# A change to a kernel

A Trainium2 kernel in Tile for eight cores. Each change is traced through the code before it is run; then its result is given, and at the end why.

## The inputs

From the reference program:

~~~python
kernel_name = 'mk_adj_resnorm_d2_adj_r2_9432c3'
~~~

The reference program's inputs, by name, type and shape, before any split over the cores:

~~~text
x: bfloat16 [5120, 64]
adj: bfloat16 [5120, 5120]
L0_gnn_W_u: bfloat16 [64, 64]
L0_gnn_diag_u: bfloat16 [2048]
L0_gnn_par_u: bfloat16 [2]
L0_gnn_W_i: bfloat16 [64, 64]
L0_gnn_diag_i: bfloat16 [3072]
L0_gnn_par_i: bfloat16 [2]
L0_gnn_ln_gamma: bfloat16 [64]
L0_gnn_ln_beta: bfloat16 [64]
L1_gnn_W: bfloat16 [64, 64]
L1_gnn_b: bfloat16 [64]
~~~

## The kernel

This version passes the check below.

~~~python
from concourse import bass, mybir
BF = mybir.dt.bfloat16
F32 = mybir.dt.float32
ALU = mybir.AluOpType
ACTF = mybir.ActivationFunctionType
ENG = mybir.EngineType
AX = mybir.AxisListType
SHARD = ("core_a", "core_b", "hbm")
GROUPS = [list(range(8))]
EPS = 1e-5
PIECES = ((0, 1), (2, 3), (4,))
G1 = 384
def input_shard_spec():
    return {"x": (SHARD, None), "adj": (None, SHARD)}
def cols(ap, a):
    return ap[:, a:512:4] if a < 4 else ap[:, 512:640]
def kernel(tc, ins, outs):
    nc = tc.nc
    V, S, T, P, Y = nc.vector, nc.scalar, nc.tensor, nc.gpsimd, nc.sync
    out = outs[0]
    adj = ins["adj"]
    with (
        tc.sbuf_pool(name="big", bufs=1) as big,
        tc.sbuf_pool(name="work", bufs=1) as wk,
        tc.psum_pool(name="ps", bufs=1) as ps,
    ):
        A = big.tile([128, 40, 640], BF, name="A")
        AT = big.tile([128, 5, 40, 128], BF, name="AT")
        eall = big.tile([128, 8, 5 * 65], BF, name="eall")
        recv = [big.tile([128, 8, len(pc) * 64], BF, name=f"recv{i}") for i, pc in enumerate(PIECES)]
        zall = [big.tile([128, 8, len(pc) * 64], BF, name=f"zall{i}") for i, pc in enumerate(PIECES)]
        gath = big.tile([128, 8, 320], BF, name="gath")
        def bank(n, shape, dt, name):
            return ps.tile(shape, dt, name=name, tag=f"b{n}")
        xb = wk.tile([128, 5, 64], BF, name="xb")
        d40 = wk.tile([40, 128], BF, name="d40")
        wui = wk.tile([128, 2, 64], BF, name="wui")
        par = wk.tile([128, 4], BF, name="par")
        gd = wk.tile([128, 2, 128], BF, name="gd")
        bb = wk.tile([128, 64], BF, name="bb")
        w1 = wk.tile([128, 128], BF, name="w1")
        def load(g, lo, hi):
            r0 = 640 * g
            Y.dma_start(
                out=A[:, 5 * g : 5 * g + 4, lo:hi],
                in_=adj[r0 : r0 + 512, lo:hi].rearrange("(p a) c -> p a c", a=4),
            )
            Y.dma_start(out=A[:, 5 * g + 4, lo:hi], in_=adj[r0 + 512 : r0 + 640, lo:hi])
        manual = tc.manual_schedule(engines={ENG.PE, ENG.DVE, ENG.Activation, ENG.SP, ENG.Pool})
        manual.__enter__()
        Y.dma_start(out=xb[:, 0:4, :], in_=ins["x"][0:512, :].rearrange("(p a) f -> p a f", a=4))
        S.dma_start(out=d40[0:16, :], in_=ins["L0_gnn_diag_u"][:].rearrange("(r p) -> r p", p=128))
        Y.dma_start(out=xb[:, 4, :], in_=ins["x"][512:640, :])
        S.dma_start(out=d40[16:40, :], in_=ins["L0_gnn_diag_i"][:].rearrange("(r p) -> r p", p=128))
        for g in range(3):
            load(g, 0, G1)
        S.preload_act_table(ACTF.Sqrt)
        P.memset(w1[:], 0.0)
        idx = wk.tile([128, 136], BF, name="idx")
        P.memset(idx[:], 1.0)
        P.affine_select(idx[:], idx[:], pattern=[[1, 136]], base=-8, channel_multiplier=-1,
                        compare_op=ALU.is_equal, fill=0.0)
        ident = idx[:, 8:136]
        for r in range(2):
            P.dma_start(out=wui[64 * r : 64 * r + 64, 0, :], in_=ins["L0_gnn_W_u"][:, :])
            P.dma_start(out=wui[64 * r : 64 * r + 64, 1, :], in_=ins["L0_gnn_W_i"][:, :])
        P.dma_start(out=par[:, 0:2], in_=ins["L0_gnn_par_u"][:].partition_broadcast(128))
        P.dma_start(out=par[:, 2:4], in_=ins["L0_gnn_par_i"][:].partition_broadcast(128))
        idd = wk.tile([40, 2, 40], BF, name="idd")
        P.memset(idd[:], 0.0)
        P.tensor_copy(idd[0:16, 0, :], ident[0:16, 0:40])
        P.tensor_tensor(idd[:, 1, :], ident[0:40, 0:40], idd[:, 0, :], ALU.subtract)
        for r in range(2):
            P.dma_start(out=w1[64 * r : 64 * r + 64, 64 * r : 64 * r + 64], in_=ins["L1_gnn_W"][:, :])
        for i, n in enumerate(("L0_gnn_ln_gamma", "L0_gnn_ln_beta")):
            P.dma_start(out=gd[:, i, 0:64], in_=ins[n][:].partition_broadcast(128))
        P.dma_start(out=bb[:], in_=ins["L1_gnn_b"][:].partition_broadcast(128))
        epsc = wk.tile([128, 1], F32, name="epsc")
        P.memset(epsc[:], EPS)
        cb = wk.tile([128, 128], BF, name="cb")
        om = wk.tile([128, 2], BF, name="om")
        P.memset(cb[:], 0.0)
        P.memset(cb[0:64, 0:64], -1.0 / 64)
        P.memset(cb[64:128, 64:128], -1.0 / 64)
        P.tensor_tensor(cb[:], cb[:], ident, ALU.add)
        P.memset(om[:], 0.0)
        P.memset(om[0:64, 0:1], 1.0)
        P.memset(om[64:128, 1:2], 1.0)
        vpid = nc.vector.partition_id()
        np_ = len(PIECES)
        with tc.collective(
            replica_groups=GROUPS,
            shared_outs=[eall[:], *[r[:] for r in recv], *[z[:] for z in zall], gath[:]],
            sems=3 + 2 * np_,
        ) as cc:
            sem_e, sem_g, sem_h, sem_z = cc.sems[0], cc.sems[1:3], cc.sems[3 : 3 + np_], cc.sems[3 + np_ : 3 + 2 * np_]
            xm = wk.tile([128, 5], F32, name="xm")
            V.tensor_reduce(xm[:], xb[:], AX.X, ALU.add)
            V.tensor_scalar(xm[:], xm[:], 1.0 / 64, None, ALU.mult)
            xc = wk.tile([128, 5, 64], F32, name="xc")
            V.tensor_tensor(xc[:], xb[:], xm[:].unsqueeze(2).to_broadcast([128, 5, 64]), ALU.subtract)
            eown = wk.tile([128, 5, 65], BF, name="eown")
            V.memset(eown[:, :, 64:65], 1.0)
            pxx = bank(2, [128, 3, 128], BF, "pxx")
            for q in range(3):
                n = 128 if q < 2 else 64
                T.transpose(pxx[0:n, q, :], xb[:].rearrange("p a f -> p (a f)")[:, 128 * q : 128 * q + n], ident)
            xt = wk.tile([128, 3, 128], BF, name="xt")
            V.tensor_copy(xt[:, 0:2, :], pxx[:, 0:2, :])
            V.tensor_copy(xt[0:64, 2, :], pxx[0:64, 2, :])
            wsum = wk.tile([128, 2], F32, name="wsum")
            V.tensor_reduce(wsum[:], wui[:], AX.X, ALU.add)
            V.tensor_scalar(wsum[:], wsum[:], 1.0 / 64, None, ALU.mult)
            wc = wk.tile([128, 2, 64], BF, name="wc")
            V.tensor_tensor(wc[:], wui[:], wsum[:].unsqueeze(2).to_broadcast([128, 2, 64]), ALU.subtract)
            pd = bank(0, [128, 5, 2, 8], F32, "pd")
            for a in range(4):
                for r in range(4):
                    T.matmul(pd[32 * r : 32 * r + 32, a, :, :], lhsT=d40[:, a::4], rhs=idd[:, :, r:40:5],
                             start=True, stop=True, tile_position=(0, 32 * r), skip_group_check=True)
            T.matmul(pd[:, 4, :, :], lhsT=d40[:], rhs=idd[:, :, 4:40:5], start=True, stop=True, skip_group_check=True)
            py0 = bank(1, [128, 3, 128], F32, "py0")
            py1 = bank(3, [128, 2, 128], F32, "py1")
            yw = [(py0, py1)[a % 2][:, a // 2, :] for a in range(5)]
            for a in range(5):
                r = 64 * (a % 2)
                T.matmul(yw[a], lhsT=xt[r : r + 64, a // 2, :], rhs=wc[r : r + 64, :, :].rearrange("p i f -> p (i f)"),
                         start=True, stop=True, skip_group_check=True)
            pp = wk.tile([128, 2], F32, name="pp")
            V.tensor_tensor(pp[:], par[:, 0:4:2], par[:, 1:4:2], ALU.mult)
            dloc = wk.tile([128, 2, 5], F32, name="dloc")
            for i in range(2):
                V.tensor_scalar(dloc[:, i, :].unsqueeze(2), pd[:, :, i, bass.ds(vpid, 1)], pp[:, i : i + 1], None, ALU.mult)
            for a in range(5):
                V.scalar_tensor_tensor(xc[:, a, :], yw[a][:, 0:64], dloc[:, 0, a : a + 1], xc[:, a, :], ALU.mult, ALU.add)
            for a in range(5):
                V.scalar_tensor_tensor(eown[:, a, 0:64], yw[a][:, 64:128], dloc[:, 1, a : a + 1], xc[:, a, :], ALU.mult, ALU.add)
            inc = cc.remote_dma_broadcast_einops(
                eall[:], eown[:].rearrange("p a f -> p (a f)"), remote_sem=sem_e, repeat="R p f -> S p R f"
            )
            cc.wait_inc(sem_e, inc, acquire=[eall[:]])
            gate = wk.tile([1, 64], BF, name="gate")
            Y.dma_start(out=gate[:], in_=eown[0:1, 4, 0:64])
            for g in range(3, 8):
                load(g, 0, G1)
            for g in range(8):
                load(g, G1, 640)
            pt = bank(7, [128, 400], F32, "pt")
            evac = [0]
            def copy_out(dst, src):
                evac[0] += 1
                if evac[0] % 2:
                    V.tensor_copy(dst, src)
                else:
                    S.copy(dst, src)
            rot = [0]
            def transposes(cs, js, banks):
                tp = bank(banks[rot[0] % len(banks)], [128, len(cs), len(js), 128], BF, "tp")
                rot[0] += 1
                for ji, j in enumerate(js):
                    for ci, c in enumerate(cs):
                        T.transpose(tp[:, ci, ji, :], A[:, j, 128 * c : 128 * c + 128], ident)
                copy_out(AT[:, cs[0] : cs[-1] + 1, js[0] : js[-1] + 1, :], tp[:])
            first = [True]
            def pass1(cs, k):
                for a in range(5):
                    for c in cs:
                        T.matmul(
                            pt[:, 65 * c : 65 * c + 65], lhsT=A[:, 5 * k + a, 128 * c : 128 * c + 128],
                            rhs=eall[:, k, 65 * a : 65 * a + 65],
                            start=first[0], stop=(k == 7 and a == 4), skip_group_check=True,
                        )
                        first[0] = False
            C1, C2 = [0, 1, 2], [3, 4]
            LAG = 3
            allb = [4, 5, 6, 2, 0, 1, 3]
            def params():
                P.tensor_copy(gd[:, :, 64:128], gd[:, :, 0:64])
                pg = bank(0, [128, 2, 128], BF, "pg")
                for i in range(2):
                    T.transpose(pg[:, i, :], gd[:, i, :], ident)
                gcol = wk.tile([128, 1], F32, name="gcol")
                V.tensor_copy(gcol[:], pg[:, 0, 0:1])
                bth = wk.tile([128, 128], BF, name="bth")
                V.tensor_scalar(bth[:], pg[:, 1, :], 0.5, None, ALU.mult)
                cb2 = wk.tile([128, 128], BF, name="cb2")
                P.tensor_scalar(cb2[:], cb[:], 2.0, None, ALU.mult)
                pcw = bank(1, [128, 128], F32, "pcw")
                T.matmul(pcw[:], lhsT=cb[:], rhs=w1[:], start=True, stop=True)
                cw2 = wk.tile([128, 128], BF, name="cw2")
                V.tensor_scalar(cw2[:], pcw[:], 2.0, None, ALU.mult)
                r1 = wk.tile([128, 2, 65], BF, name="r1")
                V.tensor_scalar(r1[:, :, 0:64], pcw[:].rearrange("p (a f) -> p a f", a=2), gcol[:, 0:1], None, ALU.mult)
                P.tensor_scalar(r1[:, :, 64:65], om[:].unsqueeze(2), gcol[:, 0:1], None, ALU.mult)
                r2 = wk.tile([128, 2, 2], BF, name="r2")
                P.tensor_copy(r2[:, :, 0:1], om[:].unsqueeze(2))
                P.tensor_scalar(r2[:, :, 1:2], om[:].unsqueeze(2), gcol[:, 0:1], gcol[:, 0:1], ALU.mult, ALU.mult)
                pX = bank(2, [128, 320], F32, "pX")
                pxc = bank(0, [128, 320], F32, "pxc")
                pgx = bank(3, [128, 3, 128], F32, "pgx")
                for q in range(3):
                    n = 128 if q < 2 else 64
                    for dst, rhs in ((pX, cw2), (pxc, cb2)):
                        T.matmul(dst[:, 128 * q : 128 * q + n], lhsT=xt[0:n, q, :], rhs=rhs[0:n, 0:n], start=True, stop=False)
                        T.matmul(dst[:, 128 * q : 128 * q + n], lhsT=bth[0:n, :], rhs=rhs[0:n, 0:n], start=False, stop=True)
                    T.matmul(pgx[0:n, q, :], lhsT=cb2[0:n, 0:n], rhs=xt[0:n, q, :], start=True, stop=False)
                    T.matmul(pgx[0:n, q, :], lhsT=cb2[0:n, 0:n], rhs=bth[0:n, :], start=False, stop=True)
                X = wk.tile([128, 5, 64], F32, name="X")
                S.copy(X[:].rearrange("p a f -> p (a f)"), pX[:])
                x2c = wk.tile([128, 5, 64], F32, name="x2c")
                S.copy(x2c[:].rearrange("p a f -> p (a f)"), pxc[:])
                sqx = wk.tile([128, 5, 64], F32, name="sqx")
                P.tensor_tensor(sqx[:], x2c[:], x2c[:], ALU.mult)
                gxt = wk.tile([128, 3, 128], F32, name="gxt")
                V.tensor_scalar(gxt[:, 0:2, :], pgx[:, 0:2, :], gcol[:, 0:1], None, ALU.mult)
                V.tensor_scalar(gxt[0:64, 2, :], pgx[0:64, 2, :], gcol[0:64, 0:1], None, ALU.mult)
                s5 = wk.tile([128, 5], F32, name="s5")
                V.tensor_reduce(s5[:], sqx[:], AX.X, ALU.add)
                sel = wk.tile([128, 896], BF, name="sel")
                P.memset(sel[:], 1.0)
                P.affine_select(sel[:], sel[:], pattern=[[1, 896]], base=-384, channel_multiplier=-1,
                                compare_op=ALU.is_equal, fill=0.0)
                return r1, r2, X, x2c, gxt, s5, sel
            for k in range(8):
                transposes(C1, [5 * k, 5 * k + 1], allb)
                transposes(C1, [5 * k + 2, 5 * k + 3], allb)
                transposes(C1, [5 * k + 4], allb)
                if k == 2:
                    r1, r2, X, x2c, gxt, s5, sel = params()
                if k >= LAG:
                    pass1(C1, k - LAG)
            for k in range(8 - LAG, 8):
                pass1(C1, k)
            t = wk.tile([128, 5, 64], BF, name="t")
            ptv = pt[:, 0:325].rearrange("p (c f) -> p c f", f=65)
            V.tensor_copy(t[:, 0:3, :], ptv[:, 0:3, 0:64])
            ph = [bank(a, [128, 8, 64], F32, f"ph{a}") for a in range(5)]
            opened = set()
            def pass2(a, k, cs, last):
                for c in cs:
                    T.matmul(ph[a][:, k, :], lhsT=AT[:, c, 5 * k + a, :], rhs=t[:, c, :],
                             start=(a not in opened), stop=(last and c == cs[-1]), skip_group_check=True)
                    opened.add(a)
            rot[0] = 0
            for k in range(8):
                transposes(C2, [5 * k, 5 * k + 1, 5 * k + 2], [5, 6])
                transposes(C2, [5 * k + 3, 5 * k + 4], [5, 6])
                if k >= 1:
                    pass1(C2, k - 1)
                for a in range(5):
                    pass2(a, k, C1, False)
            pass1(C2, 7)
            V.tensor_copy(t[:, 3:5, :], ptv[:, 3:5, 0:64])
            deg = wk.tile([128, 5], F32, name="deg")
            V.tensor_scalar(deg[:].unsqueeze(2), ptv[:, :, 64:65], 1.0, None, ALU.add)
            dsp = wk.tile([128, 5, 2], BF, name="dsp")
            for i, pc in enumerate(PIECES):
                nb = len(pc)
                hs = wk.tile([128, 8, nb, 64], BF, name=f"hs{i}")
                for ai, a in enumerate(pc):
                    for k in range(8):
                        pass2(a, k, C2, True)
                    if a % 2 == 0:
                        S.copy(hs[:, :, ai, :], ph[a][:])
                    else:
                        V.tensor_copy(hs[:, :, ai, :], ph[a][:])
                inc = cc.remote_dma_broadcast_einops(
                    recv[i][:], hs[:].rearrange("p k a f -> p k (a f)"), remote_sem=sem_h[i], rearrange="R p S f -> S p R f"
                )
                cc.wait_inc(sem_h[i], inc, acquire=[recv[i][:]])
            V.tensor_copy(dsp[:, :, 0], deg[:])
            V.tensor_tensor(dsp[:, :, 1], deg[:], dsp[:, :, 0], ALU.subtract)
            pdg = bank(5, [128, 4, 2], F32, "pdg")
            for a in range(4):
                for c in range(4):
                    o = 384 - 128 * c + a
                    T.matmul(pdg[:, a, :], lhsT=sel[:, o : o + 509 : 4], rhs=dsp[:, c, :],
                             start=(c == 0), stop=(c == 3), skip_group_check=True)
            degl = wk.tile([128, 5], F32, name="degl")
            V.tensor_reduce(degl[:, 0:4], pdg[:], AX.X, ALU.add)
            V.tensor_copy(degl[:, 4:5], deg[:, 4:5])
            pos = wk.tile([128, 5], F32, name="pos")
            V.tensor_scalar(pos[:], degl[:], 0.0, None, ALU.is_gt)
            dinv = wk.tile([128, 5], F32, name="dinv")
            V.tensor_scalar(dinv[:], degl[:], 1e-30, None, ALU.max)
            S.activation(dinv[:], dinv[:], ACTF.Sqrt)
            V.reciprocal(dinv[:], dinv[:])
            V.tensor_tensor(dinv[:], dinv[:], pos[:], ALU.mult)
            L = [dict() for _ in PIECES]
            def ln_a(i):
                d, pc = L[i], PIECES[i]
                n, q = 64 * len(pc), pc[0] // 2
                pht = bank((6, 5, 6)[i], [128, 128], F32, "pht")
                for s in range(8):
                    T.matmul(pht[0:n, :], lhsT=recv[i][:, s, :], rhs=ident, start=(s == 0), stop=(s == 7))
                d["sq"] = wk.tile([128, 128], BF, name=f"sq{i}")
                d["htb"] = wk.tile([128, 128], BF, name=f"htb{i}")
                d["hx"] = wk.tile([128, 128], BF, name=f"hx{i}")
                S.activation(d["sq"][0:n, :], pht[0:n, :], ACTF.Square)
                V.tensor_copy(d["htb"][0:n, :], pht[0:n, :])
                V.tensor_tensor(d["hx"][0:n, :], pht[0:n, :], gxt[0:n, q, :], ALU.mult)
            def ln_b(i):
                d, pc = L[i], PIECES[i]
                nb = len(pc)
                n, a0 = 64 * nb, pc[0]
                pst = bank((0, 1, 2)[i], [128, 2, 68], F32, "pst")
                T.matmul(pst[:, 0:nb, 65:67], lhsT=d["sq"][0:n, :], rhs=r2[0:n, 0:nb, :], start=True, stop=True, skip_group_check=True)
                T.matmul(pst[:, 0:nb, 0:65], lhsT=d["htb"][0:n, :], rhs=r1[0:n, 0:nb, :], start=False, stop=True, skip_group_check=True)
                T.matmul(pst[:, 0:nb, 67:68], lhsT=d["hx"][0:n, :], rhs=om[0:n, 0:nb].unsqueeze(2), start=False, stop=True, skip_group_check=True)
                st = d["st"] = wk.tile([128, 6, nb], F32, name=f"st{i}")
                rs1, rs2, m = st[:, 0, :], st[:, 1, :], st[:, 2, :]
                sv = pst[:, 0:nb, 64:68].rearrange("p a s -> p s a")
                S.activation(rs1, sv[:, 1, :], ACTF.Sqrt, bias=epsc[:, 0:1], scale=1.0 / 64)
                sm = d["sm"] = wk.tile([128, 4, nb], F32, name=f"sm{i}")
                V.tensor_copy(sm[:], sv)
                V.scalar_tensor_tensor(m, sm[:, 0, :], -1.0 / 64, sm[:, 0, :], ALU.mult, ALU.mult)
                V.tensor_tensor(m, m, sm[:, 2, :], ALU.add)
                V.reciprocal(rs1, rs1)
                V.tensor_tensor(m, m, rs1, ALU.mult)
                V.scalar_tensor_tensor(m, sm[:, 3, :], 2.0, m, ALU.mult, ALU.add)
                V.tensor_tensor(m, m, rs1, ALU.mult)
                V.tensor_tensor(m, m, s5[:, a0 : a0 + nb], ALU.add)
                S.activation(rs2, m, ACTF.Sqrt, bias=epsc[:, 0:1], scale=1.0 / 64)
                yv = d["yv"] = wk.tile([128, nb, 64], F32, name=f"yv{i}")
                for ai in range(nb):
                    V.scalar_tensor_tensor(yv[:, ai, :], pst[:, ai, 0:64], st[:, 0, ai : ai + 1], X[:, a0 + ai, :],
                                           ALU.mult, ALU.add)
            def ln_c(i):
                d, pc = L[i], PIECES[i]
                nb, a0 = len(pc), pc[0]
                st = d["st"]
                rs2, m = st[:, 1, :], st[:, 2, :]
                V.reciprocal(rs2, rs2)
                V.tensor_tensor(m, rs2, dinv[:, a0 : a0 + nb], ALU.mult)
                z = d["z"] = wk.tile([128, nb, 64], BF, name=f"z{i}")
                V.tensor_tensor(z[:], d["yv"][:], m.unsqueeze(2).to_broadcast([128, nb, 64]), ALU.mult)
                inc = cc.remote_dma_broadcast_einops(
                    zall[i][:], z[:].rearrange("p a f -> p (a f)"), remote_sem=sem_z[i], repeat="R p f -> S p R f"
                )
                cc.wait_inc(sem_z[i], inc, acquire=[zall[i][:]])
            def hrow(i):
                nb = len(PIECES[i])
                phr = L[i]["phr"] = bank((5, 6, 7)[i], [128, nb, 64], F32, "phr")
                for s in range(8):
                    T.matmul(phr[:], lhsT=ident, rhs=recv[i][:, s, :].rearrange("p (a f) -> p a f", f=64),
                             start=(s == 0), stop=(s == 7))
            def resid(i):
                d, pc = L[i], PIECES[i]
                nb, a0 = len(pc), pc[0]
                st, sm = d["st"], d["sm"]
                V.scalar_tensor_tensor(st[:, 3, :], sm[:, 0, :], -1.0 / 64, st[:, 0, :], ALU.mult, ALU.mult)
                hg = wk.tile([128, nb, 64], F32, name=f"hg{i}")
                V.tensor_tensor(hg[:], d["phr"][:], gd[:, 0:1, 0:64].to_broadcast([128, nb, 64]), ALU.mult)
                x1 = d["x1"] = wk.tile([128, nb, 64], F32, name=f"x1{i}")
                for ai in range(nb):
                    V.scalar_tensor_tensor(hg[:, ai, :], hg[:, ai, :], st[:, 0, ai : ai + 1], x2c[:, a0 + ai, :],
                                           ALU.mult, ALU.add)
                    V.tensor_scalar(x1[:, ai, :], hg[:, ai, :], st[:, 3, ai : ai + 1], st[:, 1, ai : ai + 1], ALU.add, ALU.mult)
            ln_a(0)
            ln_b(0)
            ln_a(1)
            ln_c(0)
            ln_b(1)
            ln_a(2)
            ln_c(1)
            ln_b(2)
            ln_c(2)
            hrow(0)
            hrow(1)
            py = [bank((3, 4, 0, 1, 2)[c], [128, 64], F32, f"py{c}") for c in range(5)]
            def own(i):
                for ai, a in enumerate(PIECES[i]):
                    T.matmul(py[a][:], lhsT=ident, rhs=L[i]["z"][:, ai, :], start=True, stop=False, skip_group_check=True)
            def pass3(i, c, k, last):
                for ai, a in enumerate(PIECES[i]):
                    T.matmul(py[c][:], lhsT=cols(A[:, 5 * k + a, :], c), rhs=zall[i][:, k, 64 * ai : 64 * ai + 64],
                             start=False, stop=(last and ai == len(PIECES[i]) - 1), skip_group_check=True)
            for i in range(np_):
                own(i)
            hrow(2)
            for i in range(np_):
                resid(i)
            for k in range(8):
                for c in range(5):
                    pass3(0, c, k, False)
            fin = wk.tile([128, 5, 64], BF, name="fin")
            fs = wk.tile([128, 4, 5], F32, name="fs")
            us = {}
            def fin_a(a):
                i = next(i for i, pc in enumerate(PIECES) if a in pc)
                u = us[a] = wk.tile([128, 64], F32, name=f"u{a}")
                V.scalar_tensor_tensor(u[:], py[a][:], dinv[:, a : a + 1], bb[:], ALU.mult, ALU.add)
                V.scalar_tensor_tensor(u[:], u[:], 0.0, L[i]["x1"][:, a - PIECES[i][0], :], ALU.max, ALU.add,
                                       accum_out=fs[:, 0, a : a + 1])
                V.tensor_scalar(fs[:, 1, a : a + 1], fs[:, 0, a : a + 1], -1.0 / 64, None, ALU.mult)
                w = wk.tile([128, 64], F32, name=f"w{a}")
                S.activation(w[:], u[:], ACTF.Square, bias=fs[:, 1, a : a + 1], accum_out=fs[:, 2, a : a + 1])
                S.activation(fs[:, 3, a : a + 1], fs[:, 2, a : a + 1], ACTF.Sqrt, bias=epsc[:, 0:1], scale=1.0 / 64)
            def fin_b(a):
                V.reciprocal(fs[:, 3, a : a + 1], fs[:, 3, a : a + 1])
                V.tensor_scalar(fin[:, a, :], us[a][:], fs[:, 1, a : a + 1], fs[:, 3, a : a + 1], ALU.add, ALU.mult)
            def gather(lo, hi, sem):
                inc = cc.remote_dma_broadcast_einops(
                    gath[:, :, 64 * lo : 64 * hi], fin[:, lo:hi, :].rearrange("p a f -> p (a f)"),
                    remote_sem=sem, repeat="R p f -> S p R f",
                )
                cc.wait_inc(sem, inc, acquire=[gath[:]])
            for c in range(5):
                for i in range(1, np_):
                    for k in range(8):
                        pass3(i, c, k, i == np_ - 1 and k == 7)
                fin_a(c)
                if c >= 1:
                    fin_b(c - 1)
            fin_b(4)
            gather(0, 3, sem_g[0])
            gather(3, 5, sem_g[1])
        ov = out[:, :].rearrange("(k n) f -> k n f", k=8)
        Y.dma_start(
            out=ov[:, 0:512, :].rearrange("k (p a) f -> p k (a f)", a=4),
            in_=gath[:, :, 0:256],
        )
        S.dma_start(out=ov[:, 512:640, :].rearrange("k p f -> p k f"), in_=gath[:, :, 256:320])
        manual.__exit__(None, None, None)
~~~

## The check

Each version is built for the chip and then run in the instruction-level simulator with its race detector on. The run must end, and the outputs must be finite and agree with the reference within bounds. A version can fail by a data race, a semaphore race, a deadlock, NaN or inf, wrong values, a read of memory that it has not written, or a refusal by the build. The simulator fills memory that was never written with NaN and refuses most reads of bytes that still belong to an earlier tile. Tile gives a tile its slot at its first write; tiles of one tag take their slots in the order in which the code first writes them, while other ready work may be reordered; a deadlock over slots is found when the kernel is built.

## Change 1, to the kernel above

~~~diff
--- before.py
+++ after.py
@@ -29,7 +29,7 @@
         eall = big.tile([128, 8, 5 * 65], BF, name="eall")
         recv = [big.tile([128, 8, len(pc) * 64], BF, name=f"recv{i}") for i, pc in enumerate(PIECES)]
         zall = [big.tile([128, 8, len(pc) * 64], BF, name=f"zall{i}") for i, pc in enumerate(PIECES)]
-        gath = big.tile([128, 8, 320], BF, name="gath")
+        gath = [big.tile([128, 8, n], BF, name=f"gath{i}") for i, n in enumerate((256, 64))]
         def bank(n, shape, dt, name):
             return ps.tile(shape, dt, name=name, tag=f"b{n}")
         xb = wk.tile([128, 5, 64], BF, name="xb")
@@ -52,24 +52,23 @@
         S.dma_start(out=d40[0:16, :], in_=ins["L0_gnn_diag_u"][:].rearrange("(r p) -> r p", p=128))
         Y.dma_start(out=xb[:, 4, :], in_=ins["x"][512:640, :])
         S.dma_start(out=d40[16:40, :], in_=ins["L0_gnn_diag_i"][:].rearrange("(r p) -> r p", p=128))
-        for g in range(3):
+        for g in range(4):
             load(g, 0, G1)
         S.preload_act_table(ACTF.Sqrt)
-        P.memset(w1[:], 0.0)
+        P.dma_start(out=wui[0:64, 0, :], in_=ins["L0_gnn_W_u"][:, :])
+        P.dma_start(out=wui[0:64, 1, :], in_=ins["L0_gnn_W_i"][:, :])
         idx = wk.tile([128, 136], BF, name="idx")
         P.memset(idx[:], 1.0)
         P.affine_select(idx[:], idx[:], pattern=[[1, 136]], base=-8, channel_multiplier=-1,
                         compare_op=ALU.is_equal, fill=0.0)
         ident = idx[:, 8:136]
-        for r in range(2):
-            P.dma_start(out=wui[64 * r : 64 * r + 64, 0, :], in_=ins["L0_gnn_W_u"][:, :])
-            P.dma_start(out=wui[64 * r : 64 * r + 64, 1, :], in_=ins["L0_gnn_W_i"][:, :])
         P.dma_start(out=par[:, 0:2], in_=ins["L0_gnn_par_u"][:].partition_broadcast(128))
         P.dma_start(out=par[:, 2:4], in_=ins["L0_gnn_par_i"][:].partition_broadcast(128))
         idd = wk.tile([40, 2, 40], BF, name="idd")
         P.memset(idd[:], 0.0)
         P.tensor_copy(idd[0:16, 0, :], ident[0:16, 0:40])
         P.tensor_tensor(idd[:, 1, :], ident[0:40, 0:40], idd[:, 0, :], ALU.subtract)
+        P.memset(w1[:], 0.0)
         for r in range(2):
             P.dma_start(out=w1[64 * r : 64 * r + 64, 64 * r : 64 * r + 64], in_=ins["L1_gnn_W"][:, :])
         for i, n in enumerate(("L0_gnn_ln_gamma", "L0_gnn_ln_beta")):
@@ -86,62 +85,69 @@
         P.memset(om[:], 0.0)
         P.memset(om[0:64, 0:1], 1.0)
         P.memset(om[64:128, 1:2], 1.0)
+        om2 = wk.tile([128, 2], BF, name="om2")
+        P.tensor_scalar(om2[:], om[:], 2.0, None, ALU.mult)
+        junk = wk.tile([128, 512], BF, name="junk")
+        V.memset(junk[:], 0.0)
+        def warm(n, b=7):
+            for _ in range(n):
+                T.matmul(bank(b, [128, 512], F32, "pj")[:], lhsT=junk[:, 0:128], rhs=junk[:], start=True, stop=True)
         vpid = nc.vector.partition_id()
         np_ = len(PIECES)
         with tc.collective(
             replica_groups=GROUPS,
-            shared_outs=[eall[:], *[r[:] for r in recv], *[z[:] for z in zall], gath[:]],
+            shared_outs=[eall[:], *[r[:] for r in recv], *[z[:] for z in zall], *[g[:] for g in gath]],
             sems=3 + 2 * np_,
         ) as cc:
             sem_e, sem_g, sem_h, sem_z = cc.sems[0], cc.sems[1:3], cc.sems[3 : 3 + np_], cc.sems[3 + np_ : 3 + 2 * np_]
+            warm(5)
+            pxx = bank(2, [64, 5, 128], BF, "pxx")
+            for a in range(5):
+                T.transpose(pxx[:, a, :], xb[:, a, :], ident)
+            xt5 = wk.tile([64, 5, 128], BF, name="xt5")
+            V.tensor_copy(xt5[:], pxx[:])
             xm = wk.tile([128, 5], F32, name="xm")
             V.tensor_reduce(xm[:], xb[:], AX.X, ALU.add)
+            wsum = wk.tile([64, 2], F32, name="wsum")
+            V.tensor_reduce(wsum[:], wui[0:64], AX.X, ALU.add)
             V.tensor_scalar(xm[:], xm[:], 1.0 / 64, None, ALU.mult)
+            V.tensor_scalar(wsum[:], wsum[:], 1.0 / 64, None, ALU.mult)
+            pp = wk.tile([128, 2], F32, name="pp")
+            V.tensor_tensor(pp[:], par[:, 0:4:2], par[:, 1:4:2], ALU.mult)
+            wc = wk.tile([64, 2, 64], BF, name="wc")
+            V.tensor_tensor(wc[:], wui[0:64], wsum[:].unsqueeze(2).to_broadcast([64, 2, 64]), ALU.subtract)
             xc = wk.tile([128, 5, 64], F32, name="xc")
             V.tensor_tensor(xc[:], xb[:], xm[:].unsqueeze(2).to_broadcast([128, 5, 64]), ALU.subtract)
             eown = wk.tile([128, 5, 65], BF, name="eown")
             V.memset(eown[:, :, 64:65], 1.0)
-            pxx = bank(2, [128, 3, 128], BF, "pxx")
-            for q in range(3):
-                n = 128 if q < 2 else 64
-                T.transpose(pxx[0:n, q, :], xb[:].rearrange("p a f -> p (a f)")[:, 128 * q : 128 * q + n], ident)
-            xt = wk.tile([128, 3, 128], BF, name="xt")
-            V.tensor_copy(xt[:, 0:2, :], pxx[:, 0:2, :])
-            V.tensor_copy(xt[0:64, 2, :], pxx[0:64, 2, :])
-            wsum = wk.tile([128, 2], F32, name="wsum")
-            V.tensor_reduce(wsum[:], wui[:], AX.X, ALU.add)
-            V.tensor_scalar(wsum[:], wsum[:], 1.0 / 64, None, ALU.mult)
-            wc = wk.tile([128, 2, 64], BF, name="wc")
-            V.tensor_tensor(wc[:], wui[:], wsum[:].unsqueeze(2).to_broadcast([128, 2, 64]), ALU.subtract)
             pd = bank(0, [128, 5, 2, 8], F32, "pd")
             for a in range(4):
                 for r in range(4):
                     T.matmul(pd[32 * r : 32 * r + 32, a, :, :], lhsT=d40[:, a::4], rhs=idd[:, :, r:40:5],
                              start=True, stop=True, tile_position=(0, 32 * r), skip_group_check=True)
             T.matmul(pd[:, 4, :, :], lhsT=d40[:], rhs=idd[:, :, 4:40:5], start=True, stop=True, skip_group_check=True)
-            py0 = bank(1, [128, 3, 128], F32, "py0")
-            py1 = bank(3, [128, 2, 128], F32, "py1")
-            yw = [(py0, py1)[a % 2][:, a // 2, :] for a in range(5)]
+            yw4 = bank(1, [128, 4, 128], F32, "yw4")
+            yw1 = bank(3, [128, 128], F32, "yw1")
+            yw = [yw4[:, 0, :], yw4[:, 1, :], yw4[:, 2, :], yw4[:, 3, :], yw1[:]]
             for a in range(5):
-                r = 64 * (a % 2)
-                T.matmul(yw[a], lhsT=xt[r : r + 64, a // 2, :], rhs=wc[r : r + 64, :, :].rearrange("p i f -> p (i f)"),
+                T.matmul(yw[a], lhsT=xt5[:, a, :], rhs=wc[:].rearrange("p i f -> p (i f)"),
                          start=True, stop=True, skip_group_check=True)
-            pp = wk.tile([128, 2], F32, name="pp")
-            V.tensor_tensor(pp[:], par[:, 0:4:2], par[:, 1:4:2], ALU.mult)
             dloc = wk.tile([128, 2, 5], F32, name="dloc")
             for i in range(2):
                 V.tensor_scalar(dloc[:, i, :].unsqueeze(2), pd[:, :, i, bass.ds(vpid, 1)], pp[:, i : i + 1], None, ALU.mult)
+            yu = wk.tile([128, 5, 64], F32, name="yu")
             for a in range(5):
-                V.scalar_tensor_tensor(xc[:, a, :], yw[a][:, 0:64], dloc[:, 0, a : a + 1], xc[:, a, :], ALU.mult, ALU.add)
+                S.activation(yu[:, a, :], yw[a][:, 0:64], ACTF.Copy, scale=dloc[:, 0, a : a + 1])
             for a in range(5):
-                V.scalar_tensor_tensor(eown[:, a, 0:64], yw[a][:, 64:128], dloc[:, 1, a : a + 1], xc[:, a, :], ALU.mult, ALU.add)
+                V.scalar_tensor_tensor(xc[:, a, :], yw[a][:, 64:128], dloc[:, 1, a : a + 1], xc[:, a, :], ALU.mult, ALU.add)
+            V.tensor_tensor(eown[:, :, 0:64], yu[:], xc[:], ALU.add)
             inc = cc.remote_dma_broadcast_einops(
                 eall[:], eown[:].rearrange("p a f -> p (a f)"), remote_sem=sem_e, repeat="R p f -> S p R f"
             )
             cc.wait_inc(sem_e, inc, acquire=[eall[:]])
             gate = wk.tile([1, 64], BF, name="gate")
             Y.dma_start(out=gate[:], in_=eown[0:1, 4, 0:64])
-            for g in range(3, 8):
+            for g in range(4, 8):
                 load(g, 0, G1)
             for g in range(8):
                 load(g, G1, 640)
@@ -195,6 +201,13 @@
                 r2 = wk.tile([128, 2, 2], BF, name="r2")
                 P.tensor_copy(r2[:, :, 0:1], om[:].unsqueeze(2))
                 P.tensor_scalar(r2[:, :, 1:2], om[:].unsqueeze(2), gcol[:, 0:1], gcol[:, 0:1], ALU.mult, ALU.mult)
+                pxp = bank(1, [128, 3, 128], BF, "pxp")
+                for q in range(3):
+                    n = 128 if q < 2 else 64
+                    T.transpose(pxp[0:n, q, :], xb[:].rearrange("p a f -> p (a f)")[:, 128 * q : 128 * q + n], ident)
+                xt = wk.tile([128, 3, 128], BF, name="xt")
+                V.tensor_copy(xt[:, 0:2, :], pxp[:, 0:2, :])
+                V.tensor_copy(xt[0:64, 2, :], pxp[0:64, 2, :])
                 pX = bank(2, [128, 320], F32, "pX")
                 pxc = bank(0, [128, 320], F32, "pxc")
                 pgx = bank(3, [128, 3, 128], F32, "pgx")
@@ -225,7 +238,8 @@
                 transposes(C1, [5 * k, 5 * k + 1], allb)
                 transposes(C1, [5 * k + 2, 5 * k + 3], allb)
                 transposes(C1, [5 * k + 4], allb)
-                if k == 2:
+                warm(1, allb[rot[0] % len(allb)])
+                if k == 1:
                     r1, r2, X, x2c, gxt, s5, sel = params()
                 if k >= LAG:
                     pass1(C1, k - LAG)
@@ -296,31 +310,30 @@
                 d["sq"] = wk.tile([128, 128], BF, name=f"sq{i}")
                 d["htb"] = wk.tile([128, 128], BF, name=f"htb{i}")
                 d["hx"] = wk.tile([128, 128], BF, name=f"hx{i}")
+                S.copy(d["htb"][0:n, :], pht[0:n, :])
                 S.activation(d["sq"][0:n, :], pht[0:n, :], ACTF.Square)
-                V.tensor_copy(d["htb"][0:n, :], pht[0:n, :])
                 V.tensor_tensor(d["hx"][0:n, :], pht[0:n, :], gxt[0:n, q, :], ALU.mult)
             def ln_b(i):
                 d, pc = L[i], PIECES[i]
                 nb = len(pc)
                 n, a0 = 64 * nb, pc[0]
                 pst = bank((0, 1, 2)[i], [128, 2, 68], F32, "pst")
-                T.matmul(pst[:, 0:nb, 65:67], lhsT=d["sq"][0:n, :], rhs=r2[0:n, 0:nb, :], start=True, stop=True, skip_group_check=True)
-                T.matmul(pst[:, 0:nb, 0:65], lhsT=d["htb"][0:n, :], rhs=r1[0:n, 0:nb, :], start=False, stop=True, skip_group_check=True)
-                T.matmul(pst[:, 0:nb, 67:68], lhsT=d["hx"][0:n, :], rhs=om[0:n, 0:nb].unsqueeze(2), start=False, stop=True, skip_group_check=True)
-                st = d["st"] = wk.tile([128, 6, nb], F32, name=f"st{i}")
-                rs1, rs2, m = st[:, 0, :], st[:, 1, :], st[:, 2, :]
-                sv = pst[:, 0:nb, 64:68].rearrange("p a s -> p s a")
-                S.activation(rs1, sv[:, 1, :], ACTF.Sqrt, bias=epsc[:, 0:1], scale=1.0 / 64)
-                sm = d["sm"] = wk.tile([128, 4, nb], F32, name=f"sm{i}")
-                V.tensor_copy(sm[:], sv)
-                V.scalar_tensor_tensor(m, sm[:, 0, :], -1.0 / 64, sm[:, 0, :], ALU.mult, ALU.mult)
-                V.tensor_tensor(m, m, sm[:, 2, :], ALU.add)
-                V.reciprocal(rs1, rs1)
-                V.tensor_tensor(m, m, rs1, ALU.mult)
-                V.scalar_tensor_tensor(m, sm[:, 3, :], 2.0, m, ALU.mult, ALU.add)
-                V.tensor_tensor(m, m, rs1, ALU.mult)
-                V.tensor_tensor(m, m, s5[:, a0 : a0 + nb], ALU.add)
-                S.activation(rs2, m, ACTF.Sqrt, bias=epsc[:, 0:1], scale=1.0 / 64)
+                T.matmul(pst[:, 0:nb, 0:65], lhsT=d["htb"][0:n, :], rhs=r1[0:n, 0:nb, :], start=True, stop=True, skip_group_check=True)
+                T.matmul(pst[:, 0:nb, 67:68], lhsT=d["hx"][0:n, :], rhs=om2[0:n, 0:nb].unsqueeze(2), start=False, stop=True, skip_group_check=True)
+                T.matmul(pst[:, 0:nb, 65:67], lhsT=d["sq"][0:n, :], rhs=r2[0:n, 0:nb, :], start=False, stop=True, skip_group_check=True)
+                st = d["st"] = wk.tile([128, 4, nb], F32, name=f"st{i}")
+                m = st[:, 2, :]
+                S.activation(st[:, 0, :], pst[:, 0:nb, 65], ACTF.Sqrt, bias=epsc[:, 0:1], scale=1.0 / 64)
+                sm = d["sm"] = wk.tile([128, nb, 4], F32, name=f"sm{i}")
+                V.tensor_copy(sm[:], pst[:, 0:nb, 64:68])
+                V.scalar_tensor_tensor(m, sm[:, :, 0], -1.0 / 64, sm[:, :, 0], ALU.mult, ALU.mult)
+                V.tensor_tensor(m, m, sm[:, :, 2], ALU.add)
+                V.reciprocal(st[:, 0, :], st[:, 0, :])
+                for ai in range(nb):
+                    V.scalar_tensor_tensor(m[:, ai : ai + 1], m[:, ai : ai + 1], st[:, 0, ai : ai + 1], sm[:, ai, 3:4], ALU.mult, ALU.add)
+                for ai in range(nb):
+                    V.scalar_tensor_tensor(m[:, ai : ai + 1], m[:, ai : ai + 1], st[:, 0, ai : ai + 1], s5[:, a0 + ai : a0 + ai + 1], ALU.mult, ALU.add)
+                S.activation(st[:, 1, :], m, ACTF.Sqrt, bias=epsc[:, 0:1], scale=1.0 / 64)
                 yv = d["yv"] = wk.tile([128, nb, 64], F32, name=f"yv{i}")
                 for ai in range(nb):
                     V.scalar_tensor_tensor(yv[:, ai, :], pst[:, ai, 0:64], st[:, 0, ai : ai + 1], X[:, a0 + ai, :],
@@ -329,11 +342,11 @@
                 d, pc = L[i], PIECES[i]
                 nb, a0 = len(pc), pc[0]
                 st = d["st"]
-                rs2, m = st[:, 1, :], st[:, 2, :]
-                V.reciprocal(rs2, rs2)
-                V.tensor_tensor(m, rs2, dinv[:, a0 : a0 + nb], ALU.mult)
+                V.reciprocal(st[:, 1, :], st[:, 1, :])
                 z = d["z"] = wk.tile([128, nb, 64], BF, name=f"z{i}")
-                V.tensor_tensor(z[:], d["yv"][:], m.unsqueeze(2).to_broadcast([128, nb, 64]), ALU.mult)
+                for ai in range(nb):
+                    V.tensor_scalar(z[:, ai, :], d["yv"][:, ai, :], st[:, 1, ai : ai + 1], dinv[:, a0 + ai : a0 + ai + 1],
+                                    ALU.mult, ALU.mult)
                 inc = cc.remote_dma_broadcast_einops(
                     zall[i][:], z[:].rearrange("p a f -> p (a f)"), remote_sem=sem_z[i], repeat="R p f -> S p R f"
                 )
@@ -348,13 +361,14 @@
                 d, pc = L[i], PIECES[i]
                 nb, a0 = len(pc), pc[0]
                 st, sm = d["st"], d["sm"]
-                V.scalar_tensor_tensor(st[:, 3, :], sm[:, 0, :], -1.0 / 64, st[:, 0, :], ALU.mult, ALU.mult)
                 hg = wk.tile([128, nb, 64], F32, name=f"hg{i}")
                 V.tensor_tensor(hg[:], d["phr"][:], gd[:, 0:1, 0:64].to_broadcast([128, nb, 64]), ALU.mult)
+                V.scalar_tensor_tensor(st[:, 3, :], sm[:, :, 0], -1.0 / 64, st[:, 0, :], ALU.mult, ALU.mult)
                 x1 = d["x1"] = wk.tile([128, nb, 64], F32, name=f"x1{i}")
                 for ai in range(nb):
                     V.scalar_tensor_tensor(hg[:, ai, :], hg[:, ai, :], st[:, 0, ai : ai + 1], x2c[:, a0 + ai, :],
                                            ALU.mult, ALU.add)
+                for ai in range(nb):
                     V.tensor_scalar(x1[:, ai, :], hg[:, ai, :], st[:, 3, ai : ai + 1], st[:, 1, ai : ai + 1], ALU.add, ALU.mult)
             ln_a(0)
             ln_b(0)
@@ -399,12 +413,13 @@
             def fin_b(a):
                 V.reciprocal(fs[:, 3, a : a + 1], fs[:, 3, a : a + 1])
                 V.tensor_scalar(fin[:, a, :], us[a][:], fs[:, 1, a : a + 1], fs[:, 3, a : a + 1], ALU.add, ALU.mult)
-            def gather(lo, hi, sem):
+            ov = out[:, :].rearrange("(k n) f -> k n f", k=8)
+            def gather(i):
+                src = (fin[:, 0:4, :], fin[:, 4:5, :])[i]
                 inc = cc.remote_dma_broadcast_einops(
-                    gath[:, :, 64 * lo : 64 * hi], fin[:, lo:hi, :].rearrange("p a f -> p (a f)"),
-                    remote_sem=sem, repeat="R p f -> S p R f",
+                    gath[i][:], src.rearrange("p a f -> p (a f)"), remote_sem=sem_g[i], repeat="R p f -> S p R f"
                 )
-                cc.wait_inc(sem, inc, acquire=[gath[:]])
+                cc.wait_inc(sem_g[i], inc, acquire=[gath[i][:]])
             for c in range(5):
                 for i in range(1, np_):
                     for k in range(8):
@@ -413,12 +428,8 @@
                 if c >= 1:
                     fin_b(c - 1)
             fin_b(4)
-            gather(0, 3, sem_g[0])
-            gather(3, 5, sem_g[1])
-        ov = out[:, :].rearrange("(k n) f -> k n f", k=8)
-        Y.dma_start(
-            out=ov[:, 0:512, :].rearrange("k (p a) f -> p k (a f)", a=4),
-            in_=gath[:, :, 0:256],
-        )
-        S.dma_start(out=ov[:, 512:640, :].rearrange("k p f -> p k f"), in_=gath[:, :, 256:320])
+            gather(0)
+            gather(1)
+            Y.dma_start(out=ov[:, 0:512, :].rearrange("k (p a) f -> p k (a f)", a=4), in_=gath[0][:])
+            S.dma_start(out=ov[:, 512:640, :].rearrange("k p f -> p k f"), in_=gath[1][:])
         manual.__exit__(None, None, None)
~~~

### Trace

1. The diff, hunk by hunk.
 - `gath` becomes two tiles, [128,8,256] and [128,8,64].
 - Four groups are loaded before the gate instead of three. `wui` is filled on partitions 0–63 only, and `P.memset(w1...)` moves down.
 - `om2`, `junk` and `warm` (matmuls into a "pj" tile, tag b7 by default) are new.
 - The prologue has new `pxx` [64,5,128] (b2), `xt5`, `wsum`/`wc` on 64 partitions, `yw4` (b1), `yw1` (b3), and `yu` from ScalarE.
 - `params()` gains `pxp` (b1) and `xt`. It is called at k == 1, after a `warm` on a rotating bank.
 - `ln_a`, `ln_b`, `ln_c` and `resid` are reordered and reindexed.
 - The gathers split 4+1, and the output DMAs move inside the collective.

2. `wui` lower half. Does anything still read partitions 64–127? The readers are `V.tensor_reduce(wsum[:], wui[0:64], ...)` and the subtract with `wui[0:64]`. Both read only what the two Pool DMAs write. `wsum` and `wc` have 64 partitions, so no unwritten byte is read. `w1` is still memset before its two diagonal-block DMAs.

3. `warm(5)`. `junk` is memset by VectorE before any matmul. Each output [128,512] F32 is 2048 bytes, exactly one bank. Five "pj" tiles take tag b7 in turn, each with a single TensorE writer and no reader, so each slot is freed once its matmul is done. `pt` takes b7 later, at its first `pass1` write, and no later `warm` names bank 7. Could a `warm` clear the bits of `pt`? The later calls pass `allb[...]`, a list of 0 to 6, and a start clears only its own bank. No.

4. `pxx`. Each transpose takes xb[:, a, :] [128,64] to [64,128]. Five of them fill 1280 bytes of one bank, all written before `V.tensor_copy(xt5[:], pxx[:])`. The product for block a is xt5[:, a, :] (K=64) against `wc` [64,128], so yw[a] = x_a · [Wu|Wi], 128 columns, as before. Blocks 0 to 3 fill `yw4`, 4·512 = 2048 bytes, one bank. Each start clears bits but not data, as the Trainium skill's PSUM page states, and none of these matmuls is continued. The values stand.

5. `S.activation(yu[:, a, :], yw[a][:, 0:64], ACTF.Copy, scale=dloc[:, 0, a : a + 1])`. ScalarE may read PSUM and take a per-partition scale. `dloc` is written by VectorE earlier. VectorE then reads columns 64:128 of the same bank: is that a collision? Tile orders two engines on one bank within a tensor, and the ScalarE reads come first in the code and do not wait on the later VectorE reads. The sum is `yu` + (yi·d1 + xc), the same three terms as before. All 64 columns of each block of `eown` are written by one add, and column 64 is memset. The gate DMA reads `eown` after it.

6. The loop at k = 0 uses banks 4, 5, 6 and leaves rot = 3, so `warm` takes allb[3] = 2. At k = 1 the transposes use 2, 0, 1, leaving rot = 6, and `warm` takes bank 3. Does bank 2's next "tp" wait on something behind it? It waits only for a "pj" matmul that precedes it on TensorE. Bank 3's "pj" waits for `yw1`, last read by the prologue's VectorE operation. At k = 7 rot = 24, and 24 % 7 = 3 selects bank 2; `ph2` follows later. In every case the holder's accessors are earlier in the code.

7. `params()` at k = 1. `pg` (b0) waits for a "tp" whose copy precedes it. `pcw` (b1) is read by `cw2` and `r1`, both VectorE, both coded before `pxp`, which takes b1 next. `pxp` is read into `xt`: q = 0, 1 on 128 partitions and q = 2 on 64, exactly the parts written. `pX` (b2), `pxc` (b0, after `gcol` and `bth` have read `pg`) and `pgx` (b3, after "pj") follow. At k = 2 the first "tp" takes bank 3 and needs both `gxt` operations, which are earlier on VectorE. No cycle forms. All of `r1`, `X`, `s5` are ready well before `ln_a`.

8. `ln_b`. The first matmul now writes columns 0:65 with start=True. The next two, with start=False, write column 67 and columns 65:67. Do these add onto old data? The start clears the bank's bits on all four quadrants, and the columns are disjoint, so both overwrite. `om2` supplies 2.0, so column 67 carries the factor that `scalar_tensor_tensor(..., 2.0, ...)` used to apply. The old chain was ((m+s2)·r + 2·s3)·r + s5; the new one is (m·r + sm3)·r + s5 with sm3 doubled. These are identical.

9. Layout: `sm` [128,nb,4] copies columns 64:68, so index 0, 2, 3 are columns 64, 66, 67. `m` is st row 2, and rows 0, 1, 3 are the only others used, so four rows suffice. For piece 2, nb = 1 and all slices are [128,1]. All pointer scalars are F32.

10. `ln_c`: z = yv·st1·dinv, equal to yv·(st1·dinv). `m` is not read afterwards. `resid` reads st[:, 1, :] after the reciprocal in `ln_c` and `sm[:, :, 0]` as column 64. The split loops keep hg before x1.

11. Gathers. `fin[:, 0:4, :]` flattens to 256 columns and `fin[:, 4:5, :]` to 64, matching the tiles. `fin_b(4)` precedes both. Each has its own semaphore, with `acquire=[gath[i][:]]` before the DMA that reads that tile. The output shapes are [128,8,256] and [128,8,64]. Could a DMA inside the collective read before arrival? It follows the acquire of its own tile, as the reads of `recv` and `zall` do. `ov` is defined before its use.

12. Space: the big tiles are 51200 + 51200 + 5200 + 3·5120 = 122960 bytes per partition. The additions are about 3.6 KiB (`junk` 1024, `yu` 1280, `xt5` 1280), far below the limit.

13. No fault was found. The riskiest new access is the shared read of bank 1 by ScalarE and VectorE in the prologue, closed by Tile's same-bank ordering and by the ScalarE loop over `yu` standing first. Next comes the reuse of b1 by `pxp`, closed by `r1` being read out earlier. The forecast is a pass.

Verdict before the run: it passes the check (chance of passing: 86 in 100).

### Result

The version passed the check.

## Why change 1 passed

A near version deadlocked:

~~~text
concourse.bass_interp.DeadlockException: Deadlock detected!
Tile pj_464 (needed by I-465, InstMatmult from kernel.py::94) is waiting for a slot of tag 'b7' of pool 'ps' (bufs=1); all of that tag's slots are held by pt_273.
If the tiles on a line above must be live at the same time, raise bufs= for their tag or give some of them another tag.
Core 0, ins I-466, InstMatmult from kernel.py::174 deadlocked waiting for instruction I-465, InstMatmult from kernel.py::94 to start in instruction I-466
Core 0, ins I-467, InstMatmult from kernel.py::174 deadlocked waiting for instruction I-466, InstMatmult from kernel.py::174 to start in instruction I-467
[cut]
~~~

From that version to this one (the hunks that bear on the fault; 3 others are left out):

~~~diff
--- before.py
+++ after.py
@@ -90,7 +90,7 @@
         junk = wk.tile([128, 512], BF, name="junk")
         V.memset(junk[:], 0.0)
-        def warm(n):
+        def warm(n, b=7):
             for _ in range(n):
-                T.matmul(bank(7, [128, 512], F32, "pj")[:], lhsT=junk[:, 0:128], rhs=junk[:], start=True, stop=True)
+                T.matmul(bank(b, [128, 512], F32, "pj")[:], lhsT=junk[:, 0:128], rhs=junk[:], start=True, stop=True)
         vpid = nc.vector.partition_id()
         np_ = len(PIECES)
@@ -239,5 +239,5 @@
                 transposes(C1, [5 * k + 2, 5 * k + 3], allb)
                 transposes(C1, [5 * k + 4], allb)
-                warm(1)
+                warm(1, allb[rot[0] % len(allb)])
                 if k == 1:
                     r1, r2, X, x2c, gxt, s5, sel = params()
~~~

The easiest place to break is the new `warm(1, allb[rot[0] % len(allb)])` inside the C1 loop. The bank it picks lies in 0 to 6, because `allb = [4, 5, 6, 2, 0, 1, 3]`. Tag `b7` is left to `pt`, which holds it from its first `pass1` write (k = 3, since LAG is 3) until the `deg` read after the loops. Only `warm(5)`, before `pt` is written, uses `b=7`.

The near version called `warm(1)`, fixed on bank 7. Its trips k = 0 to 3 issue a warm matmul before the first `pass1`, so those get the slot. At k = 4 the new `pj` needs `b7`, while `pt` still has later TensorE matmuls and VectorE reads. Those matmuls come after the warm on the same engine, whose order is fixed by `manual_schedule`. The message says so: `pj_464`, needed by I-465, waits for a slot of `b7` held by `pt_273`, and I-466 waits for I-465. Counted through the printed code and diffs, line 94 is the `T.matmul` of `warm` and line 174 that of `pass1`, so I-466 and I-467 are `pass1` matmuls.

The deciding rule comes from the message and from the check: with bufs=1 a tile of a tag waits until the slot's holder is released. On the rotating banks each holder's accessors precede the warm in the code, so it can proceed.

On a chip. No chip run of this version is shown, and a pass in the simulator leaves that open.

The trace in hindsight. The forecast was right. Step 3 decided it, with "no later `warm` names bank 7", and step 6 added that the rotating banks' holders finish earlier: banks 2 and 3 at k = 0 and 1, and rot = 24, so bank 2, at k = 7. Recounted, these hold, as do 1280 bytes for `pxx`, 2048 for `yw4` and 122960 for the big tiles. Two details are loose, and neither bears on the result: the three additions listed in step 12 sum to 3584 bytes, which is 3.5 KiB and not 3.6, and `[Wu|Wi]` in step 4 stands for the centred weights in `wc`. Step 3 tested bank 7 for cleared bits, whereas the near version's fault there was a slot wait; the same line closes both. Step 13 ranked the shared read of bank 1 riskiest, while the near version broke on `b7`. The pass settles, for the checker, the doubts over `pst` bits, `pxp` on b1 and the split gathers.

To carry over. When filler matmuls are added in a loop on a one-buffer PSUM tag, check whether a long-lived accumulator takes that tag on some trip and still has uses later in the same engine's order.
